# A change to a kernel

A Trainium2 kernel in Tile. Each change is traced through the code before it is run; then its result is given, and at the end why.

## The inputs

From the reference program:

~~~python
kernel_name = 'mk_xattn_ffn_d1_seqx_r4_a1f975'
~~~

The reference program's inputs, by name, type and shape:

~~~text
x: float32 [4, 512, 512]
ctx_1024: float32 [4, 512, 256]
L0_xattn_Wq: float32 [512, 512]
L0_xattn_bq: float32 [512]
L0_xattn_Wk: float32 [256, 512]
L0_xattn_bk: float32 [512]
L0_xattn_Wv: float32 [256, 512]
L0_xattn_bv: float32 [512]
L0_xattn_Wkv_dca: float32 [256, 1024]
L0_xattn_bkv_dca: float32 [1024]
L0_xattn_qn_w: float32 [32]
L0_xattn_qn_b: float32 [32]
L0_xattn_kn_w: float32 [32]
L0_xattn_kn_b: float32 [32]
L0_xattn_kn_dca_w: float32 [32]
L0_xattn_kn_dca_b: float32 [32]
L0_xattn_Wo: float32 [512, 512]
L0_xattn_bo: float32 [512]
L0_ffn_gate_w: float32 [64, 512]
L0_ffn_w_gate: float32 [64, 352, 512]
L0_ffn_w_up: float32 [64, 352, 512]
L0_ffn_w_down: float32 [64, 512, 352]
L0_ffn_sh_gate: float32 [704, 512]
L0_ffn_sh_up: float32 [704, 512]
L0_ffn_sh_down: float32 [512, 704]
~~~

## The kernel

This version passes the check below. Parts that the changes do not touch are left out, as marked.

~~~python
from contextlib import ExitStack
import concourse.bass as bass
import concourse.tile as tile
from concourse import mybir
from concourse.masks import make_identity, make_upper_triangular
from concourse._compat import with_exitstack
F32 = mybir.dt.float32
I32 = mybir.dt.int32
U32 = mybir.dt.uint32
AF = mybir.ActivationFunctionType
ALU = mybir.AluOpType
AX = mybir.AxisListType
P = 128
B, S, D = 4, 512, 512
SC, KD = 512, 256
DCA = 16
SM = SC - DCA
H, HD = 16, 32
NT = B * S // P
TB = S // P
NC = D // P
E, F, TOPK = 64, 352, 6
CAP = 2 * ((B * S * TOPK + E - 1) // E)
CT = CAP // P
NCOL = E * CT
NSLOT = E * CAP
FS = 704
FC = [(0, 128), (128, 128), (256, 96)]
FSC = [(i * P, min(P, FS - i * P)) for i in range((FS + P - 1) // P)]
SCALE = HD ** -0.5
LN_EPS, QK_EPS = 1e-5, 1e-6
WIDTHS = (160, 192, 224, 256, CAP)
HALF = P // 2
BEFORE = 2
FAR = float(1 << 20)
@with_exitstack
def xattn_moe_kernel(ctx, tc, a, out):
    nc = tc.nc
    const = ctx.enter_context(tc.tile_pool(name="const", bufs=1))
    keep = ctx.enter_context(tc.tile_pool(name="keep", bufs=1))
    dram = ctx.enter_context(tc.tile_pool(name="dram", bufs=1, space=bass.MemoryType.DRAM))
    h2_d = dram.tile([B * S, D], F32, name="h2_d")
    list_d = [dram.tile([NSLOT, 1], I32, name=f"list_d{k}") for k in range(TOPK)]
    eo_d = dram.tile([NSLOT, D], F32, name="eo_d")
    acc = keep.tile([P, NT, D], F32, name="acc")
    nc.sync.dma_start(acc[:, 0, :], a["x"][0:P, :])
    ident = const.tile([P, P], F32, name="ident")
    make_identity(nc, ident)
    before = const.tile([P, P], F32, name="before")
    make_upper_triangular(nc, before, val=1.0, diag=False)
    ones = const.tile([P, P], F32, name="ones")
    nc.gpsimd.memset(ones, 1.0)
    mhalf = const.tile([P, H], F32, name="mhalf")
    nc.gpsimd.memset(mhalf, -0.5)
    expert_id = const.tile([P, E], F32, name="expert_id")
    nc.gpsimd.iota(expert_id, pattern=[[1, E]], base=0, channel_multiplier=0,
                   allow_small_or_imprecise_dtypes=True)
    token_id = const.tile([P, NT], I32, name="token_id")
    nc.gpsimd.iota(token_id, pattern=[[P, NT]], base=0, channel_multiplier=1)
    zero_i = const.tile([P, NCOL], I32, name="zero_i")
    nc.gpsimd.memset(zero_i, 0)
    for k in range(TOPK):
        nc.gpsimd.dma_start(list_d[k].rearrange("(p c) o -> p (c o)", p=P), zero_i)
    slot_get = keep.tile([P, NT, TOPK], I32, name="slot_get")
    top_w = keep.tile([P, NT, TOPK], F32, name="top_w")
    taken = keep.tile([P, E], F32, name="taken")
    nc.gpsimd.memset(taken, 0.0)
    def layernorm_of(pool, src, tag):
        st = pool.tile([P, 6], F32, tag=tag + "_st", name=tag + "_st")
        nc.vector.bn_stats(st, src)
        mv = pool.tile([P, 2], F32, tag=tag + "_mv", name=tag + "_mv")
        nc.vector.bn_aggr(mv, st)
        ve = pool.tile([P, 1], F32, tag=tag + "_ve", name=tag + "_ve")
        nc.vector.tensor_scalar(ve, mv[:, 1:2], LN_EPS, None, ALU.add)
        r = pool.tile([P, 1], F32, tag=tag + "_r", name=tag + "_r")
        nc.gpsimd.tensor_tensor(r, ve, mhalf[:, :1], ALU.pow)
        return mv[:, 0:1], r
    slabs = ctx.enter_context(tc.tile_pool(name="slabs", bufs=8))
    def slab(*shape):
        n = 1
        for m in shape:
            n *= m
        names = "abc"[:len(shape)]
        return slabs.tile([P, NC * D], F32, tag="slab", name="slab")[:, :n].rearrange(
            f"p ({' '.join(names)}) -> p {' '.join(names)}", **dict(zip(names, shape)))
    sh_gu, sh_down = [], []
    def load_shared():
        for c in range(NC):
            sh_gu.append(slab(2 * FS))
            nc.sync.dma_start(sh_gu[-1], a["sh_guT"][c * P:(c + 1) * P, :])
        for f in range(0, len(FSC), 3):
            sh_down.append(slab(3, D))
            full = min(3, FS // P - f)
            nc.sync.dma_start(sh_down[-1][:, :full, :],
                              a["sh_downT"][f * P:(f + full) * P, :].rearrange("(c p) n -> p c n", p=P))
            if full < 3:
                nc.sync.dma_start(sh_down[-1][:FS % P, full, :], a["sh_downT"][(f + full) * P:, :])
    def swiglu(get, fc, f0, fn, hid, xT):
        def product(dst, w0):
            for c in range(NC):
                nc.tensor.matmul(dst, sh_gu[c][:, w0:w0 + P], xT[:, c, :], start=c == 0, stop=c == NC - 1)
        pg, pu = get.pair()
        product(pg, f0)
        if fn == P:
            product(pu, FS + FS % P + f0)
        else:
            pu = pg[fn:]
        sg = get.sg()
        nc.scalar.activation(sg[:fn], pg[:fn], AF.Silu)
        nc.vector.tensor_tensor(hid[fc // 3][:fn, fc % 3, :], sg[:fn], pu[:fn], ALU.mult)
    def shared(b, get):
        hin = get.hin()
        nc.sync.dma_start(hin, h2_d[b * S:(b + 1) * S, :].rearrange("(m p) n -> p m n", p=P))
        yield
        xT = slab(NC, S)
        for d in range(NC):
            tp = get.tp()
            for m in range(TB):
                nc.tensor.transpose(tp[:, m * P:(m + 1) * P], hin[:, m, d * P:(d + 1) * P], ident)
            nc.vector.tensor_copy(xT[:, d, :], tp)
        hid = [get.hid() for _ in range(0, len(FSC), 3)]
        for fc, (f0, fn) in enumerate(FSC):
            yield
            swiglu(get, fc, f0, fn, hid, xT)
        for m in range(TB):
            yield
            pd = get.pd()
            for fc, (f0, fn) in enumerate(FSC):
                nc.tensor.matmul(pd, hid[fc // 3][:fn, fc % 3, m * P:(m + 1) * P], sh_down[fc // 3][:fn, fc % 3, :],
                                 start=fc == 0, stop=fc == len(FSC) - 1)
            t = b * TB + m
            nc.vector.tensor_tensor(acc[:, t, :], pd, acc[:, t, :], ALU.add)
    with ExitStack() as att:
        wts = att.enter_context(tc.tile_pool(name="wts", bufs=1))
        w2 = att.enter_context(tc.tile_pool(name="w2", bufs=2))
        small = att.enter_context(tc.tile_pool(name="small", bufs=4))
        ps_s = att.enter_context(tc.tile_pool(name="ps_s", bufs=2, space=bass.MemoryType.PSUM))
        ps_x = att.enter_context(tc.tile_pool(name="ps_x", bufs=2, space=bass.MemoryType.PSUM))
        ps_m = att.enter_context(tc.tile_pool(name="ps_m", bufs=1, space=bass.MemoryType.PSUM))
        ps_c = att.enter_context(tc.tile_pool(name="ps_c", bufs=1, space=bass.MemoryType.PSUM))
        wq = slab(NC, D)
        wkv, wkvd = slab(2, KD // P, D), slab(2, KD // P, D)
        wk, wv, wkd, wvd = wkv[:, 0], wkv[:, 1], wkvd[:, 0], wkvd[:, 1]
        kv_rows = slab(4, 1, D)
        wo = wts.tile([P, NC, D], F32, name="wo")
        gate = wts.tile([P, NC, E], F32, name="gate")
        rows = {n: wts.tile([P, 1, D], F32, name=n) for n in ("bq", "bo")}
        rows.update((n, kv_rows[:, i]) for i, n in enumerate(("bk", "bv", "bkd", "bvd")))
        lnp = wts.tile([P, 6], F32, name="lnp")
        yd = wts.tile([B * DCA, KD], F32, name="yd")
        ys = {}
        def load_y(b):
            for i in range(SC // P):
                ys[b, i] = w2.tile([P, KD], F32, tag="y", name="y", bufs=5)
                nc.sync.dma_start(ys[b, i], a["ctx"][b * SC + i * P:b * SC + (i + 1) * P, :])
        def load_w(eng, dst, n):
            eng.dma_start(dst, a[n].rearrange("(c p) n -> p c n", p=P))
        def load_row(eng, n):
            eng.dma_start(rows[n][:, 0, :], a[n].partition_broadcast(P))
# ... lines 160 to 178 left out
        def centred(w, n):
            v = w.rearrange("p c (h d) -> p (c h) d", d=HD)
            m = small.tile([P, NC * H], F32, tag="ce", name="ce")[:, :n * H]
            nc.vector.tensor_reduce(m, v, AX.X, ALU.add)
            nc.vector.tensor_scalar(m, m, -1.0 / HD, None, ALU.mult)
            nc.vector.tensor_tensor(v, v, m.unsqueeze(2).to_broadcast([P, n * H, HD]), ALU.add)
# ... lines 185 to 188 left out
        def bank():
            return ps_x.tile([P, 512], F32, tag="x", name="x")
        def wide_bank():
            return ps_m.tile([P, 512], F32, tag="mm", name="mm")
        def transposes(src, n, m=P):
            tp = bank().rearrange("p (c n) -> p c n", n=P)
            for c in range(n):
                nc.tensor.transpose(tp[:, c, :m], src[:, c * P:(c + 1) * P], ident[:m, :m])
            return tp[:, :n, :m]
        def head_norm(dst, ps, bias, j, rest, m=P):
            cen = w2.tile([P, D], F32, tag="hn_cen", name="hn_cen")
            nc.vector.tensor_tensor(cen[:m], ps[:m], bias[:m, 0, :], ALU.add)
            sq = w2.tile([P, D], F32, tag="hn_sq", name="hn_sq")
# ... lines 202 to 204 left out
            var = small.tile([P, H], F32, tag="hn_var", name="hn_var")
            nc.vector.tensor_reduce(var[:m], sq[:m].rearrange("p (h d) -> p h d", h=H), AX.X, ALU.add)
            nc.vector.tensor_scalar(var[:m], var[:m], 1.0 / HD, QK_EPS, ALU.mult, ALU.add)
            r = small.tile([P, H], F32, tag="hn_r", name="hn_r")
# ... lines 209 to 215 left out
            nc.scalar.activation(dst, tp, AF.Identity, bias=lnp[:, j + 1:j + 2], scale=lnp[:, j:j + 1])
        def project(ps, lT, w, m=P, part=None):
            n = w.shape[1]
            for c in range(n) if part is None else range(part * n // 2, (part + 1) * n // 2):
                nc.tensor.matmul(ps[:m], lT[:, c, :], w[:, c, :], start=c == 0, stop=c == n - 1)
        vd = wts.tile([B * DCA, D], F32, name="vd")
        kTd = wts.tile([P, B, NC, NC * DCA], F32, name="kTd")
        nc.gpsimd.memset(kTd, 0.0)
        def tails():
# ... lines 225 to 227 left out
            ydT = w2.tile([P, KD // P, m], F32, tag="ydT", name="ydT", bufs=1)
# ... lines 229 to 237 left out
            kd = w2.tile([P, NC, m], F32, tag="kd", name="kd", bufs=1)
# ... lines 239 to 243 left out
        def context_tile(b, i, kT, kv):
            y = ys.pop((b, i))
            yT = w2.tile([P, KD // P, P], F32, tag="yT", name="yT")
# ... lines 247 to 260 left out
        def query_tile(t, qT, made_tail):
            xn = w2.tile([P, D], F32, tag="xn", name="xn", bufs=1)
# ... lines 263 to 267 left out
            xnT = w2.tile([P, NC, P], F32, tag="xnT", name="xnT", bufs=1)
# ... lines 269 to 285 left out
            nd = small.tile([P, H], F32, tag="nd", name="nd")
# ... lines 287 to 293 left out
        def scores(g, qT, kT):
            pss = []
            for r in range(NC):
                if r % 2 == 0:
                    pss.append(ps_s.tile([P, 2, SC], F32, tag="ps", name="ps"))
                nc.tensor.matmul(pss[-1][:, r % 2, :SM], qT[r * HD:(r + 1) * HD, g, :],
                                 kT[r * HD:(r + 1) * HD, g, :SM], start=True, stop=True)
            nm = small.tile([P, NC], F32, tag="nm", name="nm")
            return pss, nm
        def maximum(pss, nm, i):
            nc.vector.tensor_reduce(nm[:, 2 * i:2 * i + 2], pss[i][:, :, :SM], AX.X, ALU.max, negate=True)
        def exponentials(pr, pss, nm, sm, g, i):
            for r in (2 * i, 2 * i + 1):
                nc.scalar.activation(pr[:, r, :SM], pss[i][:, r % 2, :SM], AF.Exp, bias=nm[:, r:r + 1],
                                     accum_out=sm[:, g * NC + r:g * NC + r + 1])
        def mix_tail(pr, g, pd, rd, sm):
            hs = slice(g * NC, (g + 1) * NC)
            f = small.tile([P, NC], F32, tag="f", name="f")
            nc.vector.tensor_tensor(f, sm[:, hs], rd[:, hs], ALU.mult)
            nc.vector.tensor_tensor(pr[:, :, SM:], pd[:, hs, :], f.unsqueeze(2).to_broadcast([P, NC, DCA]),
                                    ALU.mult)
        def turned(pr, c):
            tp = bank().rearrange("p (h n) -> p h n", n=P)
            for r in range(NC):
                nc.tensor.transpose(tp[:, r, :], pr[:, r, c * P:(c + 1) * P], ident)
            return tp
        def copied(tp, engine):
            pT = w2.tile([P, NC, P], F32, tag="pT", name="pT", bufs=5)
            (engine.copy if engine is nc.scalar else engine.tensor_copy)(pT, tp)
            return pT
        def values(pc, g, c, pT, kv):
            for r in range(NC):
                h = g * NC + r
                nc.tensor.matmul(pc[r * HD:(r + 1) * HD, g, :], kv[:, c, h * HD:(h + 1) * HD], pT[:, r, :],
                                 start=c == 0, stop=c == SC // P - 1)
        def inverse_sums(sm):
            rs = small.tile([P, H], F32, tag="rs", name="rs")
            nc.vector.reciprocal(rs, sm)
            wide = w2.tile([P, H, HD], F32, tag="wide", name="wide", bufs=1)
            nc.gpsimd.tensor_copy(wide, rs.unsqueeze(2).to_broadcast([P, H, HD]))
            return wide
        def finish(t, pc, wide):
            pb = transposes(wide.rearrange("p h d -> p (h d)"), NC)
            rb = w2.tile([P, NC, P], F32, tag="rb", name="rb", bufs=1)
            nc.scalar.copy(rb, pb)
            cT = w2.tile([P, NC, P], F32, tag="cT", name="cT", bufs=1)
            nc.vector.tensor_tensor(cT, pc, rb, ALU.mult)
            yield
            po = wide_bank()
            project(po, cT, wo, part=0)
            yield
            project(po, cT, wo, part=1)
            nc.vector.tensor_tensor(acc[:, t, :], po, acc[:, t, :], ALU.add)
            mean, r = layernorm_of(small, acc[:, t, :], "ln2")
            h2 = w2.tile([P, D], F32, tag="h2", name="h2")
            nc.gpsimd.tensor_scalar(h2, acc[:, t, :], mean, r, ALU.subtract, ALU.mult)
            nc.sync.dma_start(h2_d[t * P:(t + 1) * P, :], h2)
            yield
            yield
            yield
            hT = w2.tile([P, NC, P], F32, tag="hT", name="hT", bufs=1)
            nc.scalar.copy(hT, transposes(h2, NC))
            yield
            yield
            pl = bank()
            project(pl[:, :E], hT, gate)
            nm = small.tile([P, 1], F32, tag="r_nm", name="r_nm")
            nc.vector.tensor_reduce(nm, pl[:, :E], AX.X, ALU.max, negate=True)
            ex = small.tile([P, E], F32, tag="r_ex", name="r_ex")
            se = small.tile([P, 1], F32, tag="r_se", name="r_se")
# ... lines 364 to 366 left out
            top = small.tile([P, 8], F32, tag="r_top", name="r_top")
            nc.vector.max(top, ex)
            ti = small.tile([P, 8], U32, tag="r_ti", name="r_ti")
            nc.vector.max_index(ti, top, ex)
            tf = small.tile([P, 8], F32, tag="r_tf", name="r_tf")
            nc.vector.tensor_copy(tf, ti)
            hot = w2.tile([P, TOPK, E], F32, tag="r_hot", name="r_hot")
            nc.vector.tensor_tensor(hot, expert_id.unsqueeze(1).to_broadcast([P, TOPK, E]),
                                    tf[:, :TOPK].unsqueeze(2).to_broadcast([P, TOPK, E]), ALU.is_equal)
            goes = small.tile([P, E], F32, tag="r_goes", name="r_goes")
            nc.vector.tensor_reduce(goes, hot.rearrange("p k e -> p e k"), AX.X, ALU.add)
            yield
            yield
            re = small.tile([P, 1], F32, tag="r_re", name="r_re")
            nc.vector.reciprocal(re, se)
            nc.vector.tensor_scalar(top[:, :TOPK], top[:, :TOPK], re, None, ALU.mult)
            ws = small.tile([P, 1], F32, tag="r_ws", name="r_ws")
            nc.vector.tensor_reduce(ws, top[:, :TOPK], AX.X, ALU.add)
            nc.vector.tensor_scalar(ws, ws, 1e-20, None, ALU.add)
            rw = small.tile([P, 1], F32, tag="r_rw", name="r_rw")
# ... lines 387 to 390 left out
            nc.vector.tensor_tensor(hot, hot, pp[:, :E].unsqueeze(1).to_broadcast([P, TOPK, E]), ALU.mult)
            nc.gpsimd.tensor_tensor(taken, taken, goes, ALU.add)
            yield
            place = small.tile([P, TOPK], F32, tag="r_place", name="r_place")
            nc.vector.tensor_reduce(place, hot, AX.X, ALU.add)
            slot = small.tile([P, TOPK], F32, tag="r_slot", name="r_slot")
            nc.vector.scalar_tensor_tensor(slot, tf[:, :TOPK], float(CAP), place, ALU.mult, ALU.add)
            far = small.tile([P, TOPK], F32, tag="r_far", name="r_far")
            nc.vector.tensor_scalar(far, place, float(CAP), FAR, ALU.is_ge, ALU.mult)
            nc.vector.tensor_tensor(slot, slot, far, ALU.add)
            put = small.tile([P, TOPK], I32, tag="r_put", name="r_put")
            nc.vector.tensor_copy(put, slot)
            nc.vector.tensor_scalar(slot_get[:, t, :], slot, float(NSLOT - 1), None, ALU.min)
            has = small.tile([P, TOPK], F32, tag="r_has", name="r_has")
            nc.vector.tensor_scalar(has, slot, float(NSLOT), rw, ALU.is_lt, ALU.mult)
            nc.vector.tensor_tensor(top_w[:, t, :], top[:, :TOPK], has, ALU.mult)
            for k in range(TOPK):
                if k % 2 == 0:
                    yield
                nc.gpsimd.indirect_dma_start(
                    out=list_d[k][:, :],
                    out_offset=bass.IndirectOffsetOnAxis(ap=put[:, k:k + 1], axis=0),
                    in_=token_id[:, t:t + 1], in_offset=None,
                    bounds_check=NSLOT - 1, oob_is_err=False)
        def new_context():
            return slab(NC, SC), slab(SC // P, D)
        def new_query():
            return w2.tile([P, NC, P], F32, tag="qT", name="qT")
        def run(gens):
            left = []
            for g in gens:
                try:
                    next(g)
                    left.append(g)
                except StopIteration:
                    pass
            return left
        def new_tail():
            return (w2.tile([P, H, DCA], F32, tag="pd", name="pd"),
                    small.tile([P, H], F32, tag="rd", name="rd"), small.tile([P, H], F32, tag="sm", name="sm"))
        kvs, qTs, tail = {0: new_context()}, {}, {}
        def query(t):
            qTs[t] = new_query()
            tail[t] = new_tail()
            return query_tile(t, qTs[t], tail[t])
        def context(b, i):
            if i == 0:
                kvs[b] = new_context()
            return context_tile(b, i, *kvs[b])
# ... lines 440 to 454 left out
        step = [0]
        side = []
        def beside():
            side.extend((n, make()) for n, make in begin.pop(step[0], ()))
            last = owner[step[0] % per_tile]
            for part in sorted(side, key=lambda p: p[0] == last):
                if next(part[1], side) is side:
                    side.remove(part)
            step[0] += 1
        def load_batch(b):
            for tn in range(b * TB, (b + 1) * TB):
                nc.sync.dma_start(acc[:, tn, :], a["x"][tn * P:(tn + 1) * P, :])
            load_y(b)
        load_batch(1)
        engines = {mybir.EngineType.PE, mybir.EngineType.Activation, mybir.EngineType.DVE, mybir.EngineType.Pool}
        with tc.manual_schedule(engines=engines):
            new = scores(0, qTs[0], kvs[0][0])
            pr = w2.tile([P, NC, SC], F32, tag="pr", name="pr")
# ... lines 473 to 475 left out
            for u, (t, g) in enumerate(units):
                b, i = divmod(t, TB)
                pd, rd, sm = tail[t]
                if g == 0:
                    pc = ps_c.tile([P, NC, P], F32, tag="pc", name="pc")
# ... lines 481 to 488 left out
                if u + 1 < len(units):
                    tn, gn = units[u + 1]
                    new = scores(gn, qTs[tn], kvs[tn // TB][0])
                    pr = w2.tile([P, NC, SC], F32, tag="pr", name="pr")
                pT = [copied(turned(pr_u, c), nc.scalar) for c in range(2)]
                if u + 1 < len(units):
                    maximum(*new, 0)
                    maximum(*new, 1)
                    exponentials(pr, *new, tail[tn][2], gn, 0)
                beside()
                pT.append(copied(turned(pr_u, 2), nc.scalar))
                pT.append(copied(turned(pr_u, 3), nc.vector))
                if u + 1 < len(units):
                    exponentials(pr, *new, tail[tn][2], gn, 1)
                for c in range(2):
                    values(pc, g, c, pT[c], kvs[b][1])
                if g < NC - 1:
                    beside()
                for c in range(2, SC // P):
                    values(pc, g, c, pT[c], kvs[b][1])
                if g == NC - 1:
                    side.append(("finish", finish(t, pc, wide)))
                    beside()
            class Here:
                hin = hid0 = staticmethod(lambda: w2.tile([P, NC, SC], F32, tag="pr", name="pr"))
                hid = staticmethod(lambda: Here.hid0()[:, :3, :])
                sg = staticmethod(lambda: w2.tile([P, NC, P], F32, tag="pT", name="pT", bufs=5).rearrange(
                    "p a b -> p (a b)"))
                pair = staticmethod(lambda: (lambda ps: (ps[:, 0, :], ps[:, 1, :]))(
                    ps_s.tile([P, 2, SC], F32, tag="ps", name="ps")))
                pd = staticmethod(lambda: ps_s.tile([P, 2, SC], F32, tag="ps", name="ps")[:, 0, :])
                tp = staticmethod(bank)
            work = shared(0, Here)
            next(work)
            for steps, fill in ((2, 2), (10, 1), (2, 1), (3, 1)):
                for _ in range(steps):
                    beside()
                for _ in range(fill):
                    next(work)
            while side:
                beside()
            for _ in work:
                pass
    swp = ctx.enter_context(tc.tile_pool(name="swp", bufs=1))
    ewp = ctx.enter_context(tc.tile_pool(name="ewp", bufs=2))
    m2 = ctx.enter_context(tc.tile_pool(name="m2", bufs=2))
    cgp = ctx.enter_context(tc.tile_pool(name="cgp", bufs=6))
    psum = ctx.enter_context(tc.tile_pool(name="psum", bufs=1, space=bass.MemoryType.PSUM))
    banks = {n: [psum.tile([P, 512], F32, name=f"{n}{i}") for i in range(2)] for n in ("pg", "pu", "tx", "pd")}
    turn = dict.fromkeys(banks, 0)
    def bank(name):
        turn[name] ^= 1
        return banks[name][turn[name]]
    class There:
        hin = staticmethod(lambda: slab(TB, D))
        hid = staticmethod(lambda: m2.tile([P, CT, D], F32, tag="eo", name="eo"))
        sg = staticmethod(lambda: m2.tile([P, 512], F32, tag="sg", name="sg"))
        pair = staticmethod(lambda: (bank("pg"), bank("pu")))
        pd = staticmethod(lambda: bank("pd"))
        tp = staticmethod(lambda: bank("tx"))
    def up_weights(e):
        wgu = ewp.tile([P, NC, 2 * F], F32, tag="wgu", name="wgu")
        nc.sync.dma_start(wgu, a["w_gu"][e])
        return wgu
    def down_weights(e):
        wd = ewp.tile([P, len(FC), D], F32, tag="wd", name="wd")
        nf = F // P
        nc.sync.dma_start(wd[:, :nf, :], a["w_down"][e, :nf * P, :].rearrange("(c p) n -> p c n", p=P))
        nc.sync.dma_start(wd[:F - nf * P, nf, :], a["w_down"][e, nf * P:, :])
        return wd
    lists = swp.tile([P, NCOL], I32, name="lists")
    kind_i = swp.tile([P, E], I32, name="kind_i")
    def plan():
        tl = bank("tx")
        for r0 in range(0, NCOL, P):
            rn = min(P, NCOL - r0)
            li = m2.tile([P, TOPK, P], I32, tag="li", name="li", bufs=1)
            for k in range(TOPK):
                nc.scalar.dma_start(li[:rn, k, :], list_d[k].rearrange("(r p) o -> r (p o)", p=P)[r0:r0 + rn, :])
            lf = m2.tile([P, P], F32, tag="lf", name="lf")
            nc.vector.tensor_reduce(lf[:rn, :], li[:rn].rearrange("p k n -> p n k"), AX.X, ALU.add)
            nc.tensor.transpose(tl[:, r0:r0 + rn], lf[:rn, :], ident[:rn, :rn])
        nc.vector.tensor_copy(lists, tl[:, :NCOL])
        total = bank("tx")
        nc.tensor.matmul(total[:, :E], ones, taken, start=True, stop=True)
        over = swp.tile([P, len(WIDTHS) - 1, E], F32, name="over")
        for i, w in enumerate(WIDTHS[:-1]):
            nc.vector.tensor_scalar(over[:, i, :], total[:, :E], float(w), None, ALU.is_gt)
        kind_f = swp.tile([P, E], F32, name="kind_f")
        nc.vector.tensor_reduce(kind_f, over.rearrange("p w e -> p e w"), AX.X, ALU.add)
        nc.vector.tensor_copy(kind_i, kind_f)
    def tokens(e):
        xg = []
        for c in range(CT):
            x = m2.tile([P, D], F32, tag=f"xg{c}", name=f"xg{c}")
            nc.gpsimd.indirect_dma_start(
                out=x[:, :], out_offset=None, in_=h2_d[:, :],
                in_offset=bass.IndirectOffsetOnAxis(ap=lists[:, e * CT + c:e * CT + c + 1], axis=0))
            xg.append(x)
        return xg
    PE = mybir.EngineType.PE
    def where_over(n, kind, work, else_work):
        k = sum(w <= n for w in WIDTHS)
        if k == 0:
            work()
        else:
            with tc.If(kind >= k) as cmp:
                work()
            with cmp.Else():
                else_work()
    def by_width(kind, work, lo=0, hi=len(WIDTHS)):
        if hi - lo == 1:
            work(WIDTHS[lo])
            return
        mid = (lo + hi) // 2
        with tc.If(kind < mid) as cmp:
            by_width(kind, work, lo, mid)
        with cmp.Else():
            by_width(kind, work, mid, hi)
    def turned_tokens(xg, kind):
        xT = m2.tile([P, NC, CAP], F32, tag="xT", name="xT")
# ... lines 610 to 614 left out
            def turn():
                for d in range(NC):
                    nc.tensor.transpose(tp[:, d, :], xg[c][:, d * P:(d + 1) * P], ident)
# ... lines 618 to 621 left out
    UP = F + n2 - HALF
    def gate_up_product(dst, w0, wgu, xT, n):
        for c in range(NC):
            nc.tensor.matmul(dst[:, :n], wgu[:, c, w0:w0 + P], xT[:, c, :n], start=c == 0, stop=c == NC - 1)
    def gate_up(hid, fc, wgu, xT, kind):
        f0, _ = FC[fc]
        pg, pu = bank("pg"), bank("pu")
        def both(n):
            gate_up_product(pg, f0, wgu, xT, n)
            gate_up_product(pu, UP + f0, wgu, xT, n)
        by_width(kind, both)
        sg = m2.tile([P, 512], F32, tag="sg", name="sg")
        nc.scalar.activation(sg[:, :CAP], pg[:, :CAP], AF.Silu)
        nc.vector.tensor_tensor(hid[:, fc, :CAP], sg[:, :CAP], pu[:, :CAP], ALU.mult)
    def gate_up_last(hid, wgu, xT, kind):
        ph, pg = bank("pu"), bank("pg")
        def both(n):
            gate_up_product(pg, f2, wgu, xT, n)
            for c in range(NC // 2):
                for i in range(2):
                    nc.tensor.matmul(ph[i * HALF:(i + 1) * HALF, :n], wgu[:, i * NC // 2 + c, UP + f2:UP + f2 + HALF],
                                     xT[:, i * NC // 2 + c, :n], start=c == 0, stop=c == NC // 2 - 1)
        by_width(kind, both)
        sg = m2.tile([P, 512], F32, tag="sg", name="sg")
        nc.scalar.activation(sg[:n2, :CAP], pg[:n2, :CAP], AF.Silu)
        nc.vector.tensor_tensor(hid[HALF:n2, 2, :CAP], sg[HALF:n2, :CAP], pg[n2:, :CAP], ALU.mult)
        uh = m2.tile([HALF, CAP], F32, tag="uh", name="uh", bufs=1)
# ... lines 649 to 651 left out
    def down(e, hid, wd, kind):
        eo = m2.tile([P, CT, D], F32, tag="eo", name="eo")
        rows = eo_d[e * CAP:(e + 1) * CAP, :]
        def part(pd, m, fc):
            fn = FC[fc][1]
            nc.tensor.matmul(pd, hid[:fn, fc, m * P:(m + 1) * P], wd[:fn, fc, :],
                             start=fc == 0, stop=fc == len(FC) - 1)
        def half(pd, i):
            for fc, (f0, fn) in enumerate(FC):
                for d in range(2):
                    nc.tensor.matmul(pd[d * HALF:(d + 1) * HALF, i * D // 2:(i + 1) * D // 2],
                                     hid[:fn, fc, P + i * HALF:P + (i + 1) * HALF],
                                     wd[:fn, fc, d * D // 2:(d + 1) * D // 2],
                                     start=fc == 0, stop=fc == len(FC) - 1)
        def little(dst, rows):
            nc.tensor.matmul(dst[:, :32], rows, wd[:, 0, :32], start=True, stop=True)
        pd0, pd1 = banks["pd"]
        part(pd0, 0, 0)
        yield
        part(pd0, 0, 1)
        where_over(2 * P, kind, lambda: [part(pd1, 2, fc) for fc in range(len(FC))],
                   lambda: little(pd1, hid[:, 0, 2 * P:]))
        nc.scalar.copy(eo[:, 2, :], pd1)
        yield
        half(pd1, 0)
        where_over(P + HALF, kind, lambda: half(pd1, 1), lambda: little(pd1[:HALF, D // 2:], hid[:, 0, P:P + HALF]))
        nc.scalar.copy(eo[:, 1, :], pd1)
        for d in range(2):
            nc.sync.dma_start(rows[P:2 * P, d * D // 2:(d + 1) * D // 2].rearrange("(i p) n -> p i n", p=HALF),
                              eo[d * HALF:(d + 1) * HALF, 1, :].rearrange("p (i n) -> p i n", i=2))
        part(pd0, 0, 2)
        nc.scalar.copy(eo[:, 0, :], pd0)
        nc.sync.dma_start(rows.rearrange("(m p) n -> p m n", p=P)[:, ::2, :], eo[:, ::2, :])
        yield
    before_experts = [shared(b, There) for b in range(1, BEFORE)]
    for work in before_experts:
        next(work)
    plan()
    held = up_weights(0)
    wd = down_weights(0)
    for work in before_experts:
        for _ in work:
            pass
    kinds = [nc.values_load(kind_i[0:1, e:e + 1], engines=[PE], min_val=0, max_val=len(WIDTHS) - 1,
                            skip_runtime_bounds_check_because="a sum of len(WIDTHS) - 1 comparisons")
             for e in range(E)]
    xg = {e: tokens(e) for e in range(2)}
    turned = turned_tokens(xg.pop(0), kinds[0])
    xT = next(turned)
    for _ in turned:
        pass
    rest = iter(())
    with tc.manual_schedule(engines={PE}):
        for e in range(E):
            wgu, xT_e = held, xT
            if e + 1 < E:
                held = up_weights(e + 1)
            if e + 2 < E:
                xg[e + 2] = tokens(e + 2)
            hid = m2.tile([P, len(FC), CAP], F32, tag="ehid", name="ehid")
            turned = turned_tokens(xg.pop(e + 1), kinds[e + 1]) if e + 1 < E else iter(())
            gate_up(hid, 0, wgu, xT_e, kinds[e])
            xT = next(turned, None)
            next(turned, None)
            next(rest, None)
            next(turned, None)
            gate_up(hid, 1, wgu, xT_e, kinds[e])
            next(rest, None)
            gate_up_last(hid, wgu, xT_e, kinds[e])
            next(rest, None)
            rest = down(e, hid, wd, kinds[e])
            if e + 1 < E:
                wd = down_weights(e + 1)
        for _ in rest:
            pass
    left = {t: TOPK + (t >= BEFORE * TB) for t in range(NT)}
    def added(t):
        left[t] -= 1
        if not left[t]:
            nc.sync.dma_start(out[t * P:(t + 1) * P, :], acc[:, t, :])
    places = [(cgp, "g")] * 6 + [(m2, f"xg{c}") for c in range(CT)] * 2
    ahead = len(places) - 2
    gathered = []
    def gather(t, k):
        pool, tag = places[len(gathered) % len(places)]
        g = pool.tile([P, D], F32, tag=tag, name=tag)
        nc.gpsimd.indirect_dma_start(
            out=g[:, :], out_offset=None, in_=eo_d[:, :],
            in_offset=bass.IndirectOffsetOnAxis(ap=slot_get[:, t, k:k + 1], axis=0))
        gathered.append((t, k, g))
    def combine(rows):
        ready = iter(rows)
        for i in range(len(rows)):
            while len(gathered) < min(i + ahead, len(rows)):
                gather(*next(ready))
            t, k, g = gathered[i]
            nc.vector.scalar_tensor_tensor(acc[:, t, :], g, top_w[:, t, k:k + 1], acc[:, t, :],
                                           ALU.mult, ALU.add)
            added(t)
            yield
    late = range(BEFORE, B)
    whole = [t for b in range(BEFORE) for t in range(b * TB, (b + 1) * TB)]
    tiles = []
    for i, b in enumerate(late):
        tiles += whole[i * len(whole) // len(late):(i + 1) * len(whole) // len(late)] + list(
            range(b * TB, (b + 1) * TB))
    sums = combine([(t, k) for t in tiles for k in range(TOPK)])
    steps = len(late) * (len(FSC) + TB)
    done = 0
    for b in late:
        for n, _ in enumerate(shared(b, There)):
            if n < 2:
                continue
            if n > len(FSC) + 1:
                added(b * TB + n - len(FSC) - 2)
            done += 1
            for _ in range(NT * TOPK * done // (steps - 4) - NT * TOPK * (done - 1) // (steps - 4)):
                next(sums, None)
        added(b * TB + TB - 1)
    for _ in sums:
        pass
def kernel(**inputs):
    import numpy as np
    import concourse.bacc as bacc
    from concourse.bass_utils import run_bass_kernel_spmd
    i = {n: np.asarray(v) for n, v in inputs.items()}
    x_, f_ = "L0_xattn_", "L0_ffn_"
    def k_v(w):
        w = w.reshape(w.shape[:-1] + (H, 2, HD))
        return [w[..., j, :].reshape(w.shape[:-3] + (D,)) for j in range(2)]
    def experts(w):
        return w.reshape(E, F, NC, P).transpose(0, 3, 2, 1)
    host = {
        "x": i["x"].reshape(B * S, D),
        "ctx": i["ctx_1024"].reshape(B * SC, KD),
        "wq": i[x_ + "Wq"], "bq": i[x_ + "bq"],
        "wo": i[x_ + "Wo"], "bo": i[x_ + "bo"],
        "gate_wT": i[f_ + "gate_w"].T,
        "w_down": i[f_ + "w_down"].transpose(0, 2, 1),
        "sh_gateT": i[f_ + "sh_gate"].T, "sh_upT": i[f_ + "sh_up"].T, "sh_downT": i[f_ + "sh_down"].T,
    }
    gate, up = experts(i[f_ + "w_gate"]), experts(i[f_ + "w_up"])
    f = FC[-1][0]
    host["w_gu"] = np.concatenate([gate, up[..., f + HALF:], up[..., :f + HALF]], axis=3)
    host["sh_guT"] = np.concatenate([host.pop("sh_gateT"), np.roll(host.pop("sh_upT"), FS % P, axis=1)], axis=1)
    host["wk"], host["wv"] = k_v(np.concatenate([i[x_ + "Wk"], i[x_ + "Wv"]], axis=1))
    host["bk"], host["bv"] = k_v(np.concatenate([i[x_ + "bk"], i[x_ + "bv"]]))
    host["wkd"], host["wvd"] = np.split(i[x_ + "Wkv_dca"], 2, axis=1)
    host["bkd"], host["bvd"] = np.split(i[x_ + "bkv_dca"], 2)
    host["lnp"] = np.stack([np.tile(i[x_ + n], P // HD) for n in
                            ("qn_w", "qn_b", "kn_w", "kn_b", "kn_dca_w", "kn_dca_b")], axis=1)
    nc = bacc.Bacc("TRN2", target_bir_lowering=False, num_devices=1)
    arrays, aps = {}, {}
    for n, v in host.items():
        v = np.ascontiguousarray(v)
        arrays[f"in_{n}"] = v
        aps[n] = nc.dram_tensor(f"in_{n}", v.shape, mybir.dt.from_np(v.dtype), kind="ExternalInput").ap()
    out = nc.dram_tensor("out", (B * S, D), F32, kind="ExternalOutput").ap()
    with tile.TileContext(nc) as tc:
        xattn_moe_kernel(tc, aps, out)
    r = run_bass_kernel_spmd(nc, [arrays], core_ids=[0])
    return r.results[0]["out"].reshape(B, S, D)
~~~

## The check

Each version is built for the chip and then run in the instruction-level simulator with its race detector on. The run must end, and the outputs must be finite and agree with the reference within bounds. A version can fail by a data race, a semaphore race, a deadlock, NaN or inf, wrong values, a read of memory that it has not written, or a refusal by the build. The simulator fills memory that was never written with NaN and refuses most reads of bytes that still belong to an earlier tile. Tile gives a tile its slot at its first write; tiles of one tag take their slots in the order in which the code first writes them, while other ready work may be reordered; a deadlock over slots is found when the kernel is built. The race detector takes semaphore waits and drains, with what follows from them, as order. Queue order serves between TensorE's matmuls and transposes, except in the row-tile case below; on another engine it does not order a compute instruction's write after an earlier compute instruction's read, whatever the distance. It also counts as data races, when nothing orders them, two engines on one PSUM bank and 32-partition quadrant, reads included; two matmuls from different row tiles of one tiling mode into one bank and quadrant; and two Pool instructions in which different Q7 cores both read or both write the same 16 partitions, the cores being counted from each operand's start partition. A wait on an engine's compute instruction covers its earlier compute instructions. Most reads of SBUF or PSUM bytes last written under another tensor's name are refused, padding included.

## Change 1, to the kernel above

~~~diff
--- before.py
+++ after.py
@@ -40,6 +40,7 @@
     keep = ctx.enter_context(tc.tile_pool(name="keep", bufs=1))
     dram = ctx.enter_context(tc.tile_pool(name="dram", bufs=1, space=bass.MemoryType.DRAM))
     h2_d = dram.tile([B * S, D], F32, name="h2_d")
+    h2T_d = dram.tile([D, B * S], F32, name="h2T_d")
     list_d = [dram.tile([NSLOT, 1], I32, name=f"list_d{k}") for k in range(TOPK)]
     eo_d = dram.tile([NSLOT, D], F32, name="eo_d")
     acc = keep.tile([P, NT, D], F32, name="acc")
@@ -95,41 +96,37 @@
                               a["sh_downT"][f * P:(f + full) * P, :].rearrange("(c p) n -> p c n", p=P))
             if full < 3:
                 nc.sync.dma_start(sh_down[-1][:FS % P, full, :], a["sh_downT"][(f + full) * P:, :])
-    def swiglu(get, fc, f0, fn, hid, xT):
+    def shared(b, get):
+        xT = slab(NC, S)
+        nc.sync.dma_start(xT, h2T_d.rearrange("(c p) n -> p c n", p=P)[:, :, b * S:(b + 1) * S])
+        yield
+        hid = [get.hid() for _ in range(0, len(FSC), 3)]
         def product(dst, w0):
             for c in range(NC):
                 nc.tensor.matmul(dst, sh_gu[c][:, w0:w0 + P], xT[:, c, :], start=c == 0, stop=c == NC - 1)
-        pg, pu = get.pair()
-        product(pg, f0)
-        if fn == P:
-            product(pu, FS + FS % P + f0)
-        else:
-            pu = pg[fn:]
-        sg = get.sg()
-        nc.scalar.activation(sg[:fn], pg[:fn], AF.Silu)
-        nc.vector.tensor_tensor(hid[fc // 3][:fn, fc % 3, :], sg[:fn], pu[:fn], ALU.mult)
-    def shared(b, get):
-        hin = get.hin()
-        nc.sync.dma_start(hin, h2_d[b * S:(b + 1) * S, :].rearrange("(m p) n -> p m n", p=P))
-        yield
-        xT = slab(NC, S)
-        for d in range(NC):
-            tp = get.tp()
-            for m in range(TB):
-                nc.tensor.transpose(tp[:, m * P:(m + 1) * P], hin[:, m, d * P:(d + 1) * P], ident)
-            nc.vector.tensor_copy(xT[:, d, :], tp)
-        hid = [get.hid() for _ in range(0, len(FSC), 3)]
         for fc, (f0, fn) in enumerate(FSC):
-            yield
-            swiglu(get, fc, f0, fn, hid, xT)
+            pg, pu = get.pair()
+            product(pg, f0)
+            if fn == P:
+                product(pu, FS + FS % P + f0)
+            else:
+                pu = pg[fn:]
+            yield
+            sg = get.sg()
+            nc.scalar.activation(sg[:fn], pg[:fn], AF.Silu)
+            nc.vector.tensor_tensor(hid[fc // 3][:fn, fc % 3, :], sg[:fn], pu[:fn], ALU.mult)
+            yield
         for m in range(TB):
-            yield
             pd = get.pd()
             for fc, (f0, fn) in enumerate(FSC):
                 nc.tensor.matmul(pd, hid[fc // 3][:fn, fc % 3, m * P:(m + 1) * P], sh_down[fc // 3][:fn, fc % 3, :],
                                  start=fc == 0, stop=fc == len(FSC) - 1)
             t = b * TB + m
             nc.vector.tensor_tensor(acc[:, t, :], pd, acc[:, t, :], ALU.add)
+            yield
+    swp = ctx.enter_context(tc.tile_pool(name="swp", bufs=1))
+    lists = swp.tile([P, NCOL], I32, name="lists")
+    kind_i = swp.tile([P, E], I32, name="kind_i")
     with ExitStack() as att:
         wts = att.enter_context(tc.tile_pool(name="wts", bufs=1))
         w2 = att.enter_context(tc.tile_pool(name="w2", bufs=2))
@@ -353,6 +350,7 @@
             yield
             hT = w2.tile([P, NC, P], F32, tag="hT", name="hT", bufs=1)
             nc.scalar.copy(hT, transposes(h2, NC))
+            nc.sync.dma_start(h2T_d.rearrange("(c p) n -> p c n", p=P)[:, :, t * P:(t + 1) * P], hT)
             yield
             yield
             pl = bank()
@@ -412,6 +410,31 @@
                     out_offset=bass.IndirectOffsetOnAxis(ap=put[:, k:k + 1], axis=0),
                     in_=token_id[:, t:t + 1], in_offset=None,
                     bounds_check=NSLOT - 1, oob_is_err=False)
+        def plan():
+            rounds = [(r0, min(P, NCOL - r0)) for r0 in range(0, NCOL, P)]
+            li = [w2.tile([P, NC, SC], F32, tag="pr", name="pr").bitcast(I32).rearrange("p a b -> p (a b)")[
+                :, :TOPK * P].rearrange("p (k n) -> p k n", k=TOPK) for _ in rounds]
+            for l, (r0, rn) in zip(li, rounds):
+                for k in range(TOPK):
+                    nc.sync.dma_start(l[:rn, k, :], list_d[k].rearrange("(r p) o -> r (p o)", p=P)[r0:r0 + rn, :])
+            total = bank()
+            nc.tensor.matmul(total[:, :E], ones, taken, start=True, stop=True)
+            over = swp.tile([P, len(WIDTHS) - 1, E], F32, name="over")
+            for i, w in enumerate(WIDTHS[:-1]):
+                nc.vector.tensor_scalar(over[:, i, :], total[:, :E], float(w), None, ALU.is_gt)
+            kind_f = swp.tile([P, E], F32, name="kind_f")
+            nc.vector.tensor_reduce(kind_f, over.rearrange("p w e -> p e w"), AX.X, ALU.add)
+            nc.vector.tensor_copy(kind_i, kind_f)
+            yield
+            lf = w2.tile([P, NC, P], F32, tag="pT", name="pT", bufs=5)
+            for i, (r0, rn) in enumerate(rounds):
+                nc.vector.tensor_reduce(lf[:rn, i, :], li[i][:rn].rearrange("p k n -> p n k"), AX.X, ALU.add)
+            yield
+            tl = bank()
+            for i, (r0, rn) in enumerate(rounds):
+                nc.tensor.transpose(tl[:, r0:r0 + rn], lf[:rn, i, :], ident[:rn, :rn])
+            nc.vector.tensor_copy(lists, tl[:, :NCOL])
+            yield
         def new_context():
             return slab(NC, SC), slab(SC // P, D)
         def new_query():
@@ -510,26 +533,31 @@
                     side.append(("finish", finish(t, pc, wide)))
                     beside()
             class Here:
-                hin = hid0 = staticmethod(lambda: w2.tile([P, NC, SC], F32, tag="pr", name="pr"))
-                hid = staticmethod(lambda: Here.hid0()[:, :3, :])
+                hid = staticmethod(lambda: w2.tile([P, NC, SC], F32, tag="pr", name="pr")[:, :3, :])
                 sg = staticmethod(lambda: w2.tile([P, NC, P], F32, tag="pT", name="pT", bufs=5).rearrange(
                     "p a b -> p (a b)"))
                 pair = staticmethod(lambda: (lambda ps: (ps[:, 0, :], ps[:, 1, :]))(
                     ps_s.tile([P, 2, SC], F32, tag="ps", name="ps")))
                 pd = staticmethod(lambda: ps_s.tile([P, 2, SC], F32, tag="ps", name="ps")[:, 0, :])
-                tp = staticmethod(bank)
+            def advance(steps, n):
+                for _ in range(n):
+                    next(steps, None)
+            (_, oldest), (_, older), (_, newer) = side
+            advance(oldest, 1)
             work = shared(0, Here)
             next(work)
-            for steps, fill in ((2, 2), (10, 1), (2, 1), (3, 1)):
-                for _ in range(steps):
-                    beside()
-                for _ in range(fill):
-                    next(work)
-            while side:
-                beside()
-            for _ in work:
-                pass
-    swp = ctx.enter_context(tc.tile_pool(name="swp", bufs=1))
+            for n_older, n_newer in ((5, 2), (4, 0), (0, 3), (0, 2), (0, 4), (0, 2)):
+                next(work)
+                advance(older, n_older)
+                advance(newer, n_newer)
+                next(work)
+            advance(newer, 4)
+            lists_made = plan()
+            for _ in range(TB):
+                next(lists_made, None)
+                next(work)
+            for steps in (oldest, older, newer, lists_made, work):
+                assert next(steps, None) is None
     ewp = ctx.enter_context(tc.tile_pool(name="ewp", bufs=2))
     m2 = ctx.enter_context(tc.tile_pool(name="m2", bufs=2))
     cgp = ctx.enter_context(tc.tile_pool(name="cgp", bufs=6))
@@ -540,12 +568,10 @@
         turn[name] ^= 1
         return banks[name][turn[name]]
     class There:
-        hin = staticmethod(lambda: slab(TB, D))
         hid = staticmethod(lambda: m2.tile([P, CT, D], F32, tag="eo", name="eo"))
         sg = staticmethod(lambda: m2.tile([P, 512], F32, tag="sg", name="sg"))
         pair = staticmethod(lambda: (bank("pg"), bank("pu")))
         pd = staticmethod(lambda: bank("pd"))
-        tp = staticmethod(lambda: bank("tx"))
     def up_weights(e):
         wgu = ewp.tile([P, NC, 2 * F], F32, tag="wgu", name="wgu")
         nc.sync.dma_start(wgu, a["w_gu"][e])
@@ -556,27 +582,6 @@
         nc.sync.dma_start(wd[:, :nf, :], a["w_down"][e, :nf * P, :].rearrange("(c p) n -> p c n", p=P))
         nc.sync.dma_start(wd[:F - nf * P, nf, :], a["w_down"][e, nf * P:, :])
         return wd
-    lists = swp.tile([P, NCOL], I32, name="lists")
-    kind_i = swp.tile([P, E], I32, name="kind_i")
-    def plan():
-        tl = bank("tx")
-        for r0 in range(0, NCOL, P):
-            rn = min(P, NCOL - r0)
-            li = m2.tile([P, TOPK, P], I32, tag="li", name="li", bufs=1)
-            for k in range(TOPK):
-                nc.scalar.dma_start(li[:rn, k, :], list_d[k].rearrange("(r p) o -> r (p o)", p=P)[r0:r0 + rn, :])
-            lf = m2.tile([P, P], F32, tag="lf", name="lf")
-            nc.vector.tensor_reduce(lf[:rn, :], li[:rn].rearrange("p k n -> p n k"), AX.X, ALU.add)
-            nc.tensor.transpose(tl[:, r0:r0 + rn], lf[:rn, :], ident[:rn, :rn])
-        nc.vector.tensor_copy(lists, tl[:, :NCOL])
-        total = bank("tx")
-        nc.tensor.matmul(total[:, :E], ones, taken, start=True, stop=True)
-        over = swp.tile([P, len(WIDTHS) - 1, E], F32, name="over")
-        for i, w in enumerate(WIDTHS[:-1]):
-            nc.vector.tensor_scalar(over[:, i, :], total[:, :E], float(w), None, ALU.is_gt)
-        kind_f = swp.tile([P, E], F32, name="kind_f")
-        nc.vector.tensor_reduce(kind_f, over.rearrange("p w e -> p e w"), AX.X, ALU.add)
-        nc.vector.tensor_copy(kind_i, kind_f)
     def tokens(e):
         xg = []
         for c in range(CT):
@@ -683,15 +688,15 @@
         nc.scalar.copy(eo[:, 0, :], pd0)
         nc.sync.dma_start(rows.rearrange("(m p) n -> p m n", p=P)[:, ::2, :], eo[:, ::2, :])
         yield
-    before_experts = [shared(b, There) for b in range(1, BEFORE)]
-    for work in before_experts:
-        next(work)
-    plan()
+    others = {b: shared(b, There) for b in range(1, B)}
+    next(others[1])
     held = up_weights(0)
     wd = down_weights(0)
-    for work in before_experts:
-        for _ in work:
+    for b in range(1, BEFORE):
+        for _ in others[b]:
             pass
+    for b in range(BEFORE, B):
+        next(others[b])
     kinds = [nc.values_load(kind_i[0:1, e:e + 1], engines=[PE], min_val=0, max_val=len(WIDTHS) - 1,
                             skip_runtime_bounds_check_because="a sum of len(WIDTHS) - 1 comparisons")
              for e in range(E)]
@@ -701,7 +706,7 @@
     for _ in turned:
         pass
     rest = iter(())
-    with tc.manual_schedule(engines={PE}):
+    with tc.manual_schedule(engines=engines):
         for e in range(E):
             wgu, xT_e = held, xT
             if e + 1 < E:
@@ -724,52 +729,55 @@
                 wd = down_weights(e + 1)
         for _ in rest:
             pass
-    left = {t: TOPK + (t >= BEFORE * TB) for t in range(NT)}
-    def added(t):
-        left[t] -= 1
-        if not left[t]:
-            nc.sync.dma_start(out[t * P:(t + 1) * P, :], acc[:, t, :])
-    places = [(cgp, "g")] * 6 + [(m2, f"xg{c}") for c in range(CT)] * 2
-    ahead = len(places) - 2
-    gathered = []
-    def gather(t, k):
-        pool, tag = places[len(gathered) % len(places)]
-        g = pool.tile([P, D], F32, tag=tag, name=tag)
-        nc.gpsimd.indirect_dma_start(
-            out=g[:, :], out_offset=None, in_=eo_d[:, :],
-            in_offset=bass.IndirectOffsetOnAxis(ap=slot_get[:, t, k:k + 1], axis=0))
-        gathered.append((t, k, g))
-    def combine(rows):
-        ready = iter(rows)
-        for i in range(len(rows)):
-            while len(gathered) < min(i + ahead, len(rows)):
-                gather(*next(ready))
-            t, k, g = gathered[i]
-            nc.vector.scalar_tensor_tensor(acc[:, t, :], g, top_w[:, t, k:k + 1], acc[:, t, :],
-                                           ALU.mult, ALU.add)
-            added(t)
-            yield
-    late = range(BEFORE, B)
-    whole = [t for b in range(BEFORE) for t in range(b * TB, (b + 1) * TB)]
-    tiles = []
-    for i, b in enumerate(late):
-        tiles += whole[i * len(whole) // len(late):(i + 1) * len(whole) // len(late)] + list(
-            range(b * TB, (b + 1) * TB))
-    sums = combine([(t, k) for t in tiles for k in range(TOPK)])
-    steps = len(late) * (len(FSC) + TB)
-    done = 0
-    for b in late:
-        for n, _ in enumerate(shared(b, There)):
-            if n < 2:
-                continue
-            if n > len(FSC) + 1:
-                added(b * TB + n - len(FSC) - 2)
-            done += 1
-            for _ in range(NT * TOPK * done // (steps - 4) - NT * TOPK * (done - 1) // (steps - 4)):
-                next(sums, None)
-        added(b * TB + TB - 1)
-    for _ in sums:
-        pass
+        left = {t: TOPK + (t >= BEFORE * TB) for t in range(NT)}
+        def added(t):
+            left[t] -= 1
+            if not left[t]:
+                nc.sync.dma_start(out[t * P:(t + 1) * P, :], acc[:, t, :])
+        places = [(cgp, "g")] * 6 + [(m2, f"xg{c}") for c in range(CT)] * 2
+        gathered = []
+        def gather(t, k):
+            pool, tag = places[len(gathered) % len(places)]
+            g = pool.tile([P, D], F32, tag=tag, name=tag)
+            nc.gpsimd.indirect_dma_start(
+                out=g[:, :], out_offset=None, in_=eo_d[:, :],
+                in_offset=bass.IndirectOffsetOnAxis(ap=slot_get[:, t, k:k + 1], axis=0))
+            gathered.append((t, k, g))
+        def combine(rows):
+            ready = iter(rows)
+            for i in range(len(rows)):
+                while len(gathered) < min(i + len(places), len(rows)):
+                    gather(*next(ready))
+                t, k, g = gathered[i]
+                nc.vector.scalar_tensor_tensor(acc[:, t, :], g, top_w[:, t, k:k + 1], acc[:, t, :],
+                                               ALU.mult, ALU.add)
+                added(t)
+                yield
+        late = range(BEFORE, B)
+        whole = [t for b in range(BEFORE) for t in range(b * TB, (b + 1) * TB)]
+        tiles = []
+        for i, b in enumerate(late):
+            tiles += whole[i * len(whole) // len(late):(i + 1) * len(whole) // len(late)] + list(
+                range(b * TB, (b + 1) * TB))
+        sums = combine([(t, k) for t in tiles for k in range(TOPK)])
+        slices = len(FSC) + TB
+        behind = len(places) - 2
+        done = 0
+        for i, b in enumerate(late):
+            for n, _ in enumerate(others[b]):
+                if n < 2 * len(FSC):
+                    if n % 2 == 0:
+                        continue
+                    step = i * slices + n // 2 + 1
+                else:
+                    m = n - 2 * len(FSC)
+                    added(b * TB + m)
+                    step = i * slices + len(FSC) + m + 1
+                while done < NT * TOPK * step // (len(late) * slices) - behind:
+                    next(sums)
+                    done += 1
+        for _ in sums:
+            pass
 def kernel(**inputs):
     import numpy as np
     import concourse.bacc as bacc
~~~

### Trace

1. The diff, in order.
   - `h2T_d`, a DRAM tile [512, 2048], is added.
   - `shared` loads `xT` from `h2T_d`. `swiglu` is inlined with a yield before and after the activation, and the yields of the down products come after each one.
   - `swp`, `lists` and `kind_i` move ahead of the attention pools.
   - `finish` stores `hT` into `h2T_d`.
   - `plan` becomes a generator inside attention, using tags `pr` and `pT` of `w2`, `bank()` in `ps_x`, and the sync queue.
   - The end of the attention part calls `oldest`, `older`, `newer`, `work` and `lists_made` by hand.
   - `There` loses `hin` and `tp`, and the old `plan` goes.
   - `others` starts batches 2 and 3 before the experts.
   - The expert loop and combine come under `manual_schedule(engines=engines)`, with up to 12 gathers ahead.

2. Is `h2T_d` laid out as `xT` wants? `hT[p, c, n]` goes to row c*128+p, column t*128+n. `xT[p, c, n]` reads row c*128+p, column b*512+n. This matches the former `tensor_copy(xT[:, d, :], tp)`. Both are SBUF/DRAM DMAs with partitions in dim 0. Batch 0 reads columns 0 to 511, written by `finish(0..3)`, which end many tiles earlier. The layout closes, and Tile orders the DRAM tile's write and read.

3. Who writes `h2T_d` for tiles 13 to 15 before `others[1..3]`? The hT section is the sixth section of `finish` (yields after cT, after part 0, then three after h2). `newer` has 1 section done, then 2, then 3 more, which makes 6. All are written inside the attention block, before `others` is created.

4. Does `(_, oldest), (_, older), (_, newer) = side` find three entries? `beside` runs twice per unit in the printed lines, so 8 times per tile. At the end the finishes have had 17, 9 and 1 sections. The manual advances are 1, 5+4=9 and 2+3+2+4+2+4=17, so each reaches 18. The printed part of `finish` has 13 yields, with lines 364-366 and 387-390 left out. Three sums agreeing on 18 fit a generator of 18 sections, but the count depends on unseen lines and stays unsettled.

5. The slabs: `sh_gu` takes 4 and `sh_down` takes 2 (FSC has 6 entries), leaving 2 of 8. `xT` of batches 0 and 1 take those two. Batch 2 follows batch 0's release, and batch 3 follows batch 1's, whose work is emitted in full before `next(others[2])`. This closes.

6. How far is `work` when `plan` starts? `shared` yields once after `xT`, then twice per fc, 12 in all. `next(work)` is called once, then 2 x 6 = 12 times. The first call loads `xT`. The next 12 cover all gate/up products and activations, and each fc pair ends at the yield after the `hid` write. So none of the four down products, `m` = 0..3, is emitted yet.

7. Which slots do these down products hold? `hid = [get.hid() for _ in range(0, len(FSC), 3)]` gives two tiles. `Here.hid` is `w2.tile([P, NC, SC], F32, tag="pr", name="pr")[:, :3, :]`. The pool is `tile_pool(name="w2", bufs=2)`, and the `pr` calls carry no `bufs`. Both `pr` slots are therefore `hid[0]` and `hid[1]`. Every `m` reads both: `hid[fc // 3]` for fc 0 to 5. The last reader of either is the group of matmuls of m = 3, so neither slot frees before that.

8. What does `plan` want? CAP = 2*((12288+63)//64) = 2*192 = 384, CT = 3, NCOL = 192. `rounds` = [(0, 128), (128, 64)]. `li` makes two more tiles of tag `pr`, and their first writes are the `nc.sync.dma_start(l[:rn, k, :], ...)` calls. The 6 KiB-per-round view (6*128 = 768 int32, 3 KiB) fits in the 8 KiB tile, so size is no matter. The first DMA into `li[0]` needs a slot, and both are held until m = 3. The DMA itself sits on the sync queue, so it can wait while compute goes on. Does anything ahead of m = 3 wait for it?

9. The loop by hand, `for _ in range(TB): next(lists_made, None); next(work)`.
   - Trip 0: `plan` emits the `li` DMAs, the `total` matmul, the `over` compares and `kind_i`. None of the compute reads `li`. Then the matmuls of m = 0 and their add.
   - Trip 1: `tensor_reduce(lf[:rn, i, :], li[i]...)` on VectorE for both rounds, then the matmuls of m = 1 on TensorE and its add on VectorE.
   - Trip 2: `nc.tensor.transpose(tl[:, r0:r0 + rn], lf[:rn, i, :], ...)`, twice, then the matmuls of m = 2.
   - Trip 3: `plan`'s end, then the matmuls of m = 3.

10. Could the scheduler put m = 2 and m = 3 ahead of the transposes? This runs inside `with tc.manual_schedule(engines=engines)`, whose set names PE, Activation, DVE and Pool. These engines keep the written order, which is what the hand interleaving relies on. TensorE therefore has m=0, m=1, transposes of `lf`, m=2, m=3. The Trainium skill also states that matmuls start and complete in program order.

11. The chain: the transposes wait for `lf`. `lf` waits for the two reduces, which wait for the `li` DMAs. These wait for a `pr` slot, which is released only after m = 3. In TensorE's order m = 3 stands behind the transposes. The circle is closed with no timing in it. VectorE has a second circle: the reduces precede the adds of m = 1 to 3. `pd` comes from `ps` with two slots, so m = 3 needs the slot of m = 1, whose add stands behind the reduce.

12. Could a `pr` slot be free otherwise? Attention's last `pr` tile was freed so that `hid` could take it. There are only two slots and two live `hid` tiles. `lf`, in the `pT` ring of five, and `bank()`, two slots in `ps_x`, are not the shortage.

13. Remaining places. `lists` and `kind_i` are written under the same names before `tokens` and `values_load`. The `bitcast(I32)` view is written wholly on `:rn` before its read. In combine, 12 gathers over 12 places are followed by the read of `gathered[0]` before the thirteenth, so the ring holds. `added(b * TB + m)` follows the add of tile m. `bank` and `step` are rebound only after the last use of the earlier meanings.

14. Weighing: the circle over the two `pr` slots follows from printed lines and holds on every schedule that keeps the written TensorE order. The section count of step 4 rests on unseen lines, and its sums suggest that it holds. The forecast is that the build finds instructions waiting on each other at `plan`'s `li` tiles.

Verdict before the run: it deadlocks (chance of passing: 5 in 100).

### Result

The version deadlocked.

~~~text
DeadlockException: Deadlock detected!
Tile slab_7424 (needed by I-7425, InstDMACopy from kernel.py::101) is waiting for a slot of tag 'slab' (without tag= or offset=, a tile's tag is its name) of pool 'slabs' (bufs=8); all of that tag's slots are held by slab_6296, slab_6298, slab_6300, slab_6302, slab_6304, slab_6306, slab_7323, slab_7422.
Tile pr_7232 (needed by I-7234, InstDMACopy from kernel.py::419) is waiting for a slot of tag 'pr' (without tag= or offset=, a tile's tag is its name) of pool 'w2' (bufs=2); all of that tag's slots are held by pr_7019, pr_7020.
If the tiles on a line above must be live at the same time, raise bufs= for their tag or give some of them another tag.
  line 818, in kernel: with tile.TileContext(nc) as tc:
~~~

## Trying a fix

Steps 7 to 11 found this fault: `pr_7019` and `pr_7020` are the two `hid` tiles, and `pr_7232`, first written at line 419, is a `li` tile. `slab_7424`, likely batch 3's `xT`, only waits behind that circle. Both rounds need 1536 words, which one free 2048-word slab holds.

~~~diff
--- before.py
+++ after.py
@@ -413,6 +413,7 @@
         def plan():
             rounds = [(r0, min(P, NCOL - r0)) for r0 in range(0, NCOL, P)]
-            li = [w2.tile([P, NC, SC], F32, tag="pr", name="pr").bitcast(I32).rearrange("p a b -> p (a b)")[
-                :, :TOPK * P].rearrange("p (k n) -> p k n", k=TOPK) for _ in rounds]
+            both = slabs.tile([P, NC * D], F32, tag="slab", name="slab").bitcast(I32)
+            li = [both[:, i * TOPK * P:(i + 1) * TOPK * P].rearrange("p (k n) -> p k n", k=TOPK)
+                  for i in range(len(rounds))]
             for l, (r0, rn) in zip(li, rounds):
                 for k in range(TOPK):
~~~

The list loads no longer need a `hid` slot. Six slabs hold shared weights; of the other two, `xT` of batch 0 has its last reader before `plan`, so `li` and batch 1's `xT` fit, and batch 2 follows a release by the reduces or by batch 0. No space is added. The remaining risk is a second fault in the expert loop or combine, now kept in written order on four engines. Chance of passing: 77 in 100.

The patched version passed the check.

The run confirms that the list loads no longer need a `hid` slot, and that no fault shows behind the circle; the patched version was not run on a chip. The patch cures the fault and keeps the interleaving. It gives up some prefetch room: with `li` in a slab, the `xT` loads of batches 1 and 2 wait for the release of batch 0's `xT` or for the reduces. A `w2` tag of its own for `li` is another place to mend, where space allows.

## Why change 1 failed

The rule: a tile gets its slot at its first write, and a held slot comes free only after its tile's last use, read or write. Where all slots of a tag are held, a borrower of the tag can never start if its consumers stand, in a kept engine order, before the last reader of every held tile. It comes from the stated check and from `tc.manual_schedule(engines=engines)`. Before the change `plan` ran after the attention part, with `li` under a tag of its own in `m2`, so `hid` and `li` never competed.

On a chip. The build stops while the instructions are being ordered, so no program exists and nothing reaches a chip.

The trace in hindsight. The forecast was right. Step 11 decided it, on the slot count of step 7 and the trips of steps 9 and 10. One false number, in step 8: "The 6 KiB-per-round view". One partition's view is 6*128 = 768 int32 of 4 bytes, 3072 bytes or 3 KiB, as its own bracket says; nothing rests on it.

Step 4 rested on left-out lines. The build got past the unpacking of `side` to `plan`'s tiles, so three entries were there; the exact 18 sections stay open. Step 5's order is sound for the version it traces. The patched version adds one short-lived slab between the `xT` of batches 0 and 1, and still passes with eight slots.

To carry over. When a step that borrows a ring's tag is interleaved by hand with work that holds all the ring's slots, count the live tiles, find the last reader of each, and check whether the kept engine order puts the borrower's consumers before all of these readers.
